# A change to a kernel

A Trainium2 kernel in raw Bass. Each change is traced through the code before it is run; then its result is given, and at the end why.

## The inputs

The reference program's inputs, by name, type and shape:

~~~text
L0_attn_x: float32 [4, 512, 512]
L0_attn_Wq: float32 [512, 512]
L0_attn_bq: float32 [512]
L0_attn_Wk: float32 [512, 512]
L0_attn_bk: float32 [512]
L0_attn_Wv: float32 [512, 512]
L0_attn_bv: float32 [512]
L0_attn_Wo: float32 [512, 512]
L0_attn_bo: float32 [512]
L0_ffn_gate_cp: float32 [8134]
L0_ffn_up_cp: float32 [8134]
L0_ffn_down_cp: float32 [8134]
~~~

## The kernel

This version passes the check below. Parts that the changes do not touch are left out, as marked.

~~~python
import math
from contextlib import ExitStack
import numpy as np
import concourse.bass as bass
from concourse import mybir
F32 = mybir.dt.float32
F32R = mybir.dt.float32r
F16 = mybir.dt.float16
BF16 = mybir.dt.bfloat16
U8 = mybir.dt.uint8
U32 = mybir.dt.uint32
ALU = mybir.AluOpType
# ... lines 13 to 15 left out
B, S, D = 4, 512, 512
H, HD = 16, 32
INTER = 2048
KC = D // P
HPC = P // HD
QT = S // P
# ... lines 22 to 47 left out
def tile_rows():
    t, seg = grid()
    phase = (t - seg).reshape(INTER, D)[:, 0]
    order = np.argsort(-phase, kind="stable").reshape(NG, P)
# ... lines 52 to 55 left out
def blend_shifted(at, step):
    out = np.zeros((4, 4, len(at)))
    for m in range(4):
        for d in range(m + 1):
            out[:, d] += CATMULL[:, m, None] * math.comb(m, d) * at ** (m - d) * step**d
# ... lines 61 to 70 left out
def weight_plan():
# ... lines 72 to 86 left out
    for g in range(NG):
        of, cols = 1 + g // 4, slice(g % 4 * P, (g % 4 + 1) * P)
        first = seg2[rows[g], 0]
        for p, (lo, hi) in enumerate(pieces(g)):
# ... lines 91 to 97 left out
            for d in range(4):
                factor[of, 4 * p + d, :, cols] = poly[:, d]
                index[of, 4 * p + d, :, cols] = s[None] + tap
        for r, h in enumerate(windows(g)):
            if h < D:
                s = seg2[rows[g], h]
                factor[of, MOM + r, :, cols] = blend(t2[rows[g], h] - s)
                index[of, MOM + r, :, cols] = s[None] + tap
# ... lines 106 to 108 left out
def moment_plan():
# ... lines 110 to 116 left out
    return basis.reshape(3, KC, P, P)
# ... lines 118 to 120 left out
def shape_constants():
    t, seg = grid()
    rows = tile_rows()
    factor, _ = weight_plan()
    basis = moment_plan()
    assert all((m, c) in BM_PAIRS or not basis[m, c].any() for m in range(3) for c in range(KC))
# ... lines 127 to 140 left out
    head = np.arange(P)[:, None] % HPC + HPC * np.arange(KC)
# ... lines 142 to 147 left out
def control_windows(points):
    _, index = weight_plan()
# ... lines 150 to 163 left out
def build_kernel(nc, x, wq, wk, wv, wo, bq, bk, bv, bo, cpts, c_factor, c_bases, c_mask, c_dist, c_ident, c_scale,
                 out):
    bases_d = nc.dram_tensor("bases_scratch", (P, BM_COLS + BD_COLS), F32, kind="Internal").ap()
# ... lines 167 to 169 left out
    xt_d = nc.dram_tensor("xt_scratch", (B * 2, XT_ROWS, S), F32, kind="Internal").ap()
    mom_d = nc.dram_tensor("moment_scratch", (B * 2, NG, MOM, S), F32, kind="Internal").ap()
    mid_d = nc.dram_tensor("mid_scratch", (B * QT, P, D), F32, kind="Internal").ap()
    x_t = x.rearrange("b (t p) d -> (b t) p d", p=P)
    out_t = out.rearrange("b (t p) d -> (b t) p d", p=P)
    with ExitStack() as outer:
        def sems(ctx, *names):
            return [ctx.enter_context(nc.semaphore(n)) for n in names]
        psum = [outer.enter_context(nc.psum_tensor(f"bank{i}", [P, 512], F32)) for i in range(8)]
        w_at = aligned(nc)
        w_room = outer.enter_context(nc.sbuf_tensor("w_room", [P, 2, 4, KC, D], F32R))
# ... lines 181 to 185 left out
        xt_room = outer.enter_context(nc.sbuf_tensor("xt_room", [P, 2, KC, S], F32R))
        v_room = outer.enter_context(nc.sbuf_tensor("v_room", [P, QT, D], F32))
        mask = v_room[:].rearrange("p a n -> p (a n)").bitcast(U8).rearrange("p (g n) -> p g n", g=NG)
        res_st = sems(outer, *[f"res_st{t}" for t in range(QT)])
# ... lines 190 to 199 left out
        stored = (res_st, xt_st)
# ... lines 201 to 208 left out
        def load_basis(sp):
            sp.wait_ge(bases_st, 64)
            sp.wait_ge(made[0], 4)
            sp.dma_start(bm_early[:].bitcast(F32).rearrange("p k e n -> p (k e n)"), moment_d).then_inc(bme_ld, 16)
# ... lines 213 to 258 left out
        def copy_across(eng, c):
            eng.wait_ge(made_lo[c], 2)
            for m in range(2):
# ... lines 262 to 265 left out
                for each in (wgu_hi, wgu_lo):
                    tiles = each[:, m, 4 * (c - 1):4 * c, :].rearrange("p g n -> p (g n)")
                    eng.dma_start(tiles[other].bitcast(F32), tiles[own].bitcast(F32)).then_inc(dup_ld[c], 16)
# ... lines 269 to 271 left out
            if part:
                return
            pad = xt_d[:, D:XT_ROWS, :].rearrange("a r n -> a (r n)").rearrange("a (k n) -> a k n", k=P // (2 * B))
            sp.dma_start(pad, c_zero.rearrange("(a k) n -> a k n", a=2 * B)).then_inc(pad_st, 16)
        first, projected = attention(nc, outer, sems, psum, w_room, v_room, xt_room, stored, lay_out,
                  (wq, wk, wv, wo), bq, bk, bv, c_dist, c_ident, c_scale, x_t, xt_d, mid_d, base,
                  (load_basis, load_chunk, load_mask, load_pieces, load_windows, load_moments, copy_across),
                  (taps_op, taps_high, taps_low), bm_early, (bme_ld, pad_st, mom_sv), mom_d)
        then = ffn(nc, outer, sems, psum, w_room, v_room, xt_room, w_at, stored, mask, factor, taps, bm_early,
            (mask_ld, made, made_lo, dup_ld, bd_ld, mom_sv, z_ld, zm_ld, chunk_ld),
            (wgu_hi, wgu_lo, bd, z, coef, in_lo), base, (load_pieces, load_windows, load_moments, copy_across),
            (taps_op, taps_high, taps_low), cpts, c_factor, moment_d, piece_d, xt_d, mom_d, mid_d, bo, out_t,
                   projected)
        block = outer.enter_context(nc.Block())
        @block.tensor
        def _(pe):
            first[0](pe)
            then[0](pe)
        @block.vector
        def _(dve):
            first[1](dve)
            then[1](dve)
        @block.scalar
        def _(act):
            first[2](act)
            then[2](act)
        @block.gpsimd
        def _(pool):
            first[3](pool)
            then[3](pool)
        @block.sync
        def _(sp):
# ... lines 304 to 315 stand in the diff
    kind, n = key
    if s < HALF:
        return -1 if kind == "o" or key == ("c", 3) else 0
    return 1 if kind in "xv" or (kind in "qk" and n < 2) else 0
def steps_keys(steps, before=True):
# ... lines 321 to 336 stand in the diff
        return 0, PJ_FIRST.index(key)
    n = at_end.index(key) if key in CARRIED and b == B - 1 else body.index(key)
    return (b if key in CARRIED else b - 1), len(PJ_FIRST) + n
def pj_use(key, b):
    times, rest = pj_before(key, b)
    return rest % 3, times * (len(PJ_BODY) // 3) + rest // 3
def pj_total(key, b):
    times, rest = pj_before(key, b, PJ_BODY_ENDS, PJ_LAST_ENDS)
    return times * len(PJ_BODY) + rest + 1
def back(b, s, n):
    if s - n >= H:
        return None
    if s - n >= 0:
        return b, s - n
    return (b - 1, s - n + H) if later(b) else None
def active(table, s, carry):
    return [key for key in table.get(s, []) if carry or place(key, s) == 0]
def attention(nc, ctx, sems, psum, w_room, v_room, xt_room, stored, lay_out, weights, bq, bk, bv,
              c_dist, c_ident, c_scale, x_t, xt_d, mid_d, base, loads, blends, bm_early, early, mom_d):
    load_basis, load_chunk, load_mask, load_pieces, load_windows, load_moments, copy_across = loads
    taps_op, taps_high, taps_low = blends
    bme_ld, pad_st, mom_sv = early
    sb = lambda n, s, dt: ctx.enter_context(nc.sbuf_tensor(n, s, dt))
    w_hi, w_lo = w_room[:, 0], w_room[:, 1]
    q_stack = sb("q_stack", [3 * HD, 2, HPC, S], F32R)
    k_stack = sb("k_stack", [3 * HD, 2, HPC, S], F32R)
    work = sb("work", [P, 3 * 2 * PROBS], F32)
    v_parts = sb("v_parts", [P, QT, H, VALUES], BF16)
    dist = sb("dist", [P, S], F32)
    bv_all = sb("bv_all", [P, D], F32)
    qk_full = sb("qk_full", [P, S], F32)
    assert aligned(nc) == base + 80 * 1024 + 256
    parts = sb("parts", [P, 4, S], F32R)
    ctx_sb = sb("ctx_sb", [P, 2, QT, P], F32)
    ctx_t = sb("ctx_t", [P, 2, KC, S], F32R)
    x_in = sb("x_in", [P, QT, D], F32)
# ... lines 373 to 375 left out
    b_qk = sb("b_qk", [P, 2, KC], F32)
    q_scale = sb("q_scale", [P, KC], F32)
    b_scaled = sb("b_scaled", [P, KC], F32)
# ... lines 379 to 381 left out
    stats = sb("stats", [P, QT, 6], F32)
# ... lines 383 to 395 left out
    x_ld = sems(ctx, *[f"x_ld{t}" for t in range(QT)])
# ... lines 397 to 401 left out
    res_st, xt_st = stored
    (ident_ld, const_ld, dist_ld, wh_ready, wl_ready, wl_pool, small_set,
     pj_full, ln_stats, ln_mv, ln_var, rstd_ready, xn_ready, xh_ready,
     full_ready, ql_ready, v_rest, v_mid, vh_ready, v_done, s_full, t_done, p_ready, hi_ready,
     lo_ready, pt_full, av_full, av_read, ctx_ready, ch_ready) = sems(
        ctx, "ident_ld", "const_ld", "dist_ld", "wh_ready", "wl_ready", "wl_pool", "small_set", "pj_full", "ln_stats", "ln_mv",
# ... lines 408 to 412 left out
        m, half = divmod(n, 2)
        return w[:, m, 2 * half:2 * half + 2, :]
    def attention_tensor(pe):
        def turn_x(b, t):
# ... lines 417 to 422 left out
            for c in range(KC):
                mm = pe.transpose(pj_bank[bank][:, c * P:(c + 1) * P], x_in[:, t, c * P:(c + 1) * P],
# ... lines 425 to 436 left out
        def project_qk(b, name, c, some=(0, 1, 2, 3)):
# ... lines 438 to 447 left out
            product(pj_bank[bank], [(w_hi[:, m, k, cols], w_lo[:, m, k, cols], xt_hi[:, k, :],
                                     xt_lo[:, k, :]) for k in range(KC)], some)
        def project_v(b, t, some=(0, 1, 2, 3)):
# ... lines 451 to 458 left out
            product(pj_bank[bank], [(xt_hi[:, k, rows], xt_lo[:, k, rows], w_hi[:, 2, k, :],
                                     w_lo[:, 2, k, :]) for k in range(KC)], some)
# ... lines 461 to 485 left out
        def weigh_values(b, s, i):
            if i == 0:
                if later(b) or s >= 1:
                    pe.wait_ge(av_read, H * b + s)
                if s % HALF == 0:
                    pe.wait_ge(v_done, 2 * QT * b + QT * (s // HALF + 1))
# ... lines 492 to 510 left out
        def project_out(b, q, some=(0, 1, 2, 3)):
            bank, used = pj_use(("o", q), b)
            if q == 0:
                c_bank, c_used = pj_use(("c", max(some) if len(some) < KC else KC - 1), b)
            if some[0] == 0:
                pe.wait_ge(pj_free[bank], used)
            if q == 0:
                pe.wait_ge(pj_free[c_bank], c_used + 1)
            if some[0] == 0:
                if q == 0:
                    if not later(b):
                        pe.wait_ge(wl_pool, 4)
            rows = slice(q * P, (q + 1) * P)
            product(pj_bank[bank], [(ctx_t[:, 0, c, rows], ctx_t[:, 1, c, rows],
                                     w_hi[:, 3, c, :], w_lo[:, 3, c, :]) for c in range(KC)], some)
        def moment(m):
            bank, used = pj_use(("m", m), B - 1)
            pe.wait_ge(pj_free[bank], used)
            if m == 0:
                pe.wait_ge(bme_ld, 16)
            some = [(n, c) for n, (of, c) in enumerate(BM_PAIRS) if of == m]
            for n, c in some:
                first, last = n == some[0][0], n == some[-1][0]
                pe.matmul(pj_bank[bank][:, :], bm_early[:, n, 0, :], xt_hi[:, c, :], start=first, stop=False)
                pe.matmul(pj_bank[bank][:, :], bm_early[:, n, 0, :], xt_lo[:, c, :], start=False, stop=False)
                mm = pe.matmul(pj_bank[bank][:, :], bm_early[:, n, 1, :], xt_hi[:, c, :], start=False, stop=last)
            mm.then_inc(pj_full, 1)
        def unit(b, s, key, some=(0, 1, 2, 3)):
            of, (kind, n) = b + place(key, s), key
            if kind in "qk":
                project_qk(of, kind, n, some)
            elif kind == "v":
                project_v(of, n, some)
            else:
                project_out(of, n, some)
# ... lines 546 to 552 stand in the diff
            for i in range(2):
                if weighed:
                    weigh_values(*weighed, i)
            for key in early:
                unit(b, s, key, (0, 1))
            for i in range(2, QT):
                if own:
                    scores(b, s, i)
            if turned:
                turn_probs(*turned, 0)
            for key in early:
                unit(b, s, key, (2,))
            if turned:
                turn_probs(*turned, 1)
            for i in range(2, QT):
                if weighed:
                    weigh_values(*weighed, i)
            for key in early if s != 2 else []:
                unit(b, s, key, (3,))
            for i in range(2, QT):
                if turned:
                    turn_probs(*turned, i)
            if s == 3 and carry:
                project_out(b - 1, 0, (3,))
            for key in rest:
                unit(b, s, key)
            for key in turns:
                (turn_x if key[0] == "x" else turn_ctx)(b + place(key, s), key[1])
        for t in range(QT):
# ... lines 582 to 588 stand in the diff
            step(0, s, False)
        for b in range(1, B):
            for s in range(HALF, H):
                step(b - 1, s, True)
            for s in range(HALF):
                step(b, s, True)
        for s in range(HALF, H + 3):
            step(B - 1, s, False)
            if s in MOMENTS:
                moment(MOMENTS[s])
            if s > H:
                project_out(B - 1, s - H - 1, (0, 1, 2))
        turn_ctx(B - 1, KC - 1)
        for q in range(2):
            project_out(B - 1, q, (3,))
# ... lines 604 to 613 stand in the diff
                dve.bn_aggr(meanvar[:, t, :], stats[:, t, :]).then_inc(ln_mv, 1)
            dve.wait_ge(ln_mv, QT * b + tiles[-1] + 1)
            two = slice(tiles[0], tiles[-1] + 1)
            dve.tensor_scalar(varp[:, two], meanvar[:, two, 1], EPS, None, ALU.add).then_inc(ln_var, 1)
        def norm_apply(b, t):
            if t % 2 == 0:
                dve.wait_ge(rstd_ready, 2 * b + t // 2 + 1)
            dve.tensor_scalar(x_in[:, t, :], x_in[:, t, :], meanvar[:, t, 0:1], rstd[:, t:t + 1],
                              ALU.subtract, ALU.mult).then_inc(xn_ready, 1)
        def x_low(b, t):
            bank, _ = pj_use(("x", t), b)
            rows = slice(t * P, (t + 1) * P)
            dve.wait_ge(xh_ready, QT * b + t + 1)
            if later(b) and t == 0:
                dve.wait_ge(xt_st, 32 * b)
            dve.tensor_tensor(xt_lo[:, :, rows], pj_bank[bank][:, :].rearrange("p (c n) -> p c n", c=KC),
                              xt_hi[:, :, rows].bitcast(F32), ALU.subtract).then_inc(pj_free[bank], 1)
        def v_take(b, t):
            bank, _ = pj_use(("v", t), b)
            dve.wait_ge(pj_full, pj_total(("v", t), b))
            if later(b) and t == 0:
                dve.wait_ge(v_done, 2 * QT * b)
            dve.tensor_tensor(v_full[:, t, :], pj_bank[bank][:, :], bv_all[:], ALU.add
                              ).then_inc(pj_free[bank], 1)
        def v_split(b, half, t):
            heads = slice(half * HALF, (half + 1) * HALF)
            full = v_full[:, t, :].rearrange("p (h d) -> p h d", h=H)[:, heads]
            n = 2 * QT * b + QT * half + t + 1
            dve.wait_ge(vh_ready, n)
            first, second, third = (v_parts[:, t, heads, 2 + part * HD:2 + (part + 1) * HD] for part in range(3))
            dve.tensor_tensor(full, full, first, ALU.subtract).then_inc(v_rest, 1)
            dve.wait_ge(v_rest, n)
            dve.tensor_copy(second, full).then_inc(v_mid, 1)
            dve.wait_ge(v_mid, n)
            dve.tensor_tensor(third, full, second, ALU.subtract).then_inc(v_done, 1)
        def bias_and_max(b, s, tiles):
            if (later(b) or s >= 2) and tiles[0] == 0:
                dve.wait_ge(lo_ready, H * b + s - 1)
            for i in tiles:
                n = (i + 1) * P
                dve.wait_ge(s_full, 64 * b + 4 * s + i + 1)
                dve.nop(nofuse=True)
# ... lines 656 to 665 left out
        def normalize(b, s):
# ... lines 667 to 673 left out
                              heads[:, :, 2:].rearrange("p q (t d) -> p q d t", t=3),
                              AX_X, ALU.add).then_inc(av_read, 1)
            dve.wait_ge(av_read, H * b + s + 1)
            if h == 0 and (later(b) or c >= 2):
                dve.wait_ge(pj_full, pj_total(("c", (c - 2) % KC), b if c >= 2 else b - 1))
            dve.tensor_tensor(ctx_sb[:, c % 2, :, h * HD:(h + 1) * HD], ctx_tmp[:, s % 2],
                              inv_sum[:, s % 2, :].unsqueeze(2).broadcast_to([P, QT, HD]),
                              ALU.mult).then_inc(ctx_ready, 1)
        def ctx_low(b, c):
            bank, _ = pj_use(("c", c), b)
            dve.wait_ge(ch_ready, KC * b + c + 1)
            dve.tensor_tensor(ctx_t[:, 1, c, :], pj_bank[bank][:, :], ctx_t[:, 0, c, :].bitcast(F32),
                              ALU.subtract).then_inc(pj_free[bank], 1)
        def add_residual(b, q):
            bank, _ = pj_use(("o", q), b)
            dve.wait_ge(pj_full, pj_total(("o", q), b))
            dve.wait_ge(res_ld[q], 16 * b + 16)
            dve.tensor_tensor(x_in[:, q, :], pj_bank[bank][:, :], x_in[:, q, :], ALU.add
                              ).then_inc(pj_free[bank], 1)
        def step(b, s, carry, carried):
            turned, weighed = back(b, s, 2), back(b, s, 3)
            last = (s - 1) % H
            before = b - 1 if s == 0 else b
            if s > H or (s == 0 and not later(b)):
                units = turns = []
            else:
                units = [(before + place(key, last), key) for key in active(UNITS, last, carried)]
                turns = [(before + place(key, last), key) for key in active(TURNS, last, carried)]
            if s < H:
                bias_and_max(b, s, (0, 1))
            for of, (kind, n) in units:
                if kind == "v":
# ... lines 706 to 711 stand in the diff
                v_split(b, 0, 0)
                v_split(b, 0, 1)
            if s == 3:
                for of, (_, c) in turns:
                    ctx_low(of, c)
            if turned:
                take_turned(*turned, 0)
                take_turned(*turned, 1)
            if weighed:
                normalize(*weighed)
            if turned:
                take_turned(*turned, 2)
            if carry and s == 9:
                norm_apply(b + 1, 0)
                norm_apply(b + 1, 1)
# ... lines 727 to 738 stand in the diff
                        v_split(b + 1, half, t)
                else:
                    v_split(b, half, t)
        def moment_low(m):
            bank, _ = pj_use(("m", m), B - 1)
            dve.wait_ge(mom_hi, m + 1)
            at = 2 * (m % 2)
            dve.tensor_tensor(parts[:, at + 1, :], pj_bank[bank][:, :], parts[:, at, :].bitcast(F32), ALU.subtract
                              ).then_inc(pj_free[bank], 1)
        def w_low(n):
            dve.wait_ge(wh_ready, n + 1)
# ... lines 750 to 757 stand in the diff
        x_low(0, 0)
        x_low(0, 1)
        w_low(1)
        x_low(0, 2)
        x_low(0, 3)
        dve.wait_ge(ident_ld, 16)
        dve.wait_ge(const_ld, 16 * 4)
        dve.memset(v_parts[:, :, :, 0:2].rearrange("p t h n -> p (t h) n"), 1.0).then_inc(small_set, 1)
        dve.tensor_copy(ident16[:], ident[:]).then_inc(small_set, 1)
        dve.tensor_tensor(b_scaled[:], b_qk[:, 0, :], q_scale[:], ALU.mult).then_inc(small_set, 1)
        w_low(2)
        w_low(3)
        bank, used = pj_use(("q", 0), 0)
        dve.wait_ge(pj_free[bank], used + 1)
# ... lines 772 to 778 stand in the diff
        for s in range(HALF):
            step(0, s, False, False)
        for b in range(1, B):
            for s in range(HALF, H):
                step(b - 1, s, True, s > HALF)
            for s in range(HALF):
                step(b, s, True, True)
                if b == B - 1 and s >= 4:
                    taps_op(dve, 0, s - 4)
        for s in range(HALF, H + 3):
            step(B - 1, s, False, False)
            if s - 1 in MOMENTS:
                moment_low(MOMENTS[s - 1])
            if s < HALF + 3:
                taps_op(dve, 0, s - 4)
            if s >= H - 4:
                taps_op(dve, 1, s - H + 4)
            if s == H + 1:
                dve.wait_ge(ql_ready, 8 * B)
                for m in range(2):
                    taps_low(dve, 0, m)
        ctx_low(B - 1, KC - 1)
        taps_op(dve, 2, 0)
        add_residual(B - 1, 0)
        for m in range(2):
            taps_low(dve, 1, m)
        add_residual(B - 1, 1)
        for n in range(1, 4):
            taps_op(dve, 2, n)
        add_residual(B - 1, 2)
        for n in range(4, 7):
            taps_op(dve, 2, n)
        add_residual(B - 1, 3)
    def attention_scalar(act):
        def x_high(b, t):
            bank, _ = pj_use(("x", t), b)
            act.wait_ge(pj_full, pj_total(("x", t), b))
            if later(b) and t == 0:
                act.wait_ge(xt_st, 32 * b)
            act.copy(xt_hi[:, :, t * P:(t + 1) * P],
                     pj_bank[bank][:, :].rearrange("p (c n) -> p c n", c=KC)).then_inc(xh_ready, 1)
        def qk_high(b, name, c):
            m = "qk".index(name)
            bank, _ = pj_use((name, c), b)
            scale = q_scale[:, c:c + 1] if m == 0 else 1.0
            bias = b_scaled[:, c:c + 1] if m == 0 else b_qk[:, 1, c:c + 1]
# ... lines 825 to 831 left out
            elif later(b):
# ... lines 833 to 835 left out
        def v_high(b, half, t):
            heads = slice(half * HALF, (half + 1) * HALF)
            if half == 0:
                bank, used = pj_use(("v", t), b)
                act.wait_ge(pj_free[bank], used + 1)
            if (later(b) or half) and t == 0:
                if later(b):
                    act.wait_ge(av_full, H * (b - 1) + HALF * (half + 1))
            act.copy(v_parts[:, t, heads, 2:2 + HD],
                     v_full[:, t, :].rearrange("p (h d) -> p h d", h=H)[:, heads]).then_inc(vh_ready, 1)
        def exponentials(b, s):
            for i in range(QT):
                act.wait_ge(t_done, 64 * b + 4 * s + i + 1)
                tile = probs[:, s % 2, OFF[i]:OFF[i] + (i + 1) * P]
                e = act.activation(tile, tile, ACT.Exp, bias=neg_max[:, s % 2, i:i + 1],
                                   scale=-1.0)
            e.then_inc(p_ready, 1)
        def probs_high(b, s):
            act.wait_ge(p_ready, H * b + s + 1)
            if later(b) or s >= 2:
                act.wait_ge(pt_full, 4 * (H * b + s - 1))
            act.copy(probs16[:, s % 2, 0, :], probs[:, s % 2, :]).then_inc(hi_ready, 1)
        def take_turned(b, s, i):
            n = 2 * (i + 1) * P
            act.wait_ge(pt_full, 4 * (H * b + s) + i + 1)
            if later(b) or s >= 2:
                act.wait_ge(av_full, H * b + s - 1)
            act.copy(probs_t[:, s % 2, 2 * OFF[i]:2 * OFF[i] + n],
                     pt_bank[i % 2][:, 0:n]).then_inc(pt_free[i % 2], 1)
        def ctx_high(b, c):
            bank, _ = pj_use(("c", c), b)
            act.wait_ge(pj_full, pj_total(("c", c), b))
            act.copy(ctx_t[:, 0, c, :], pj_bank[bank][:, :]).then_inc(ch_ready, 1)
        def step(b, s, carry):
# ... lines 870 to 875 stand in the diff
            for key in active(UNITS, s, carry):
                if key[0] in "qk":
                    qk_high(b + place(key, s), *key)
# ... lines 879 to 887 stand in the diff
            act.wait_ge(pj_full, pj_total(("m", m), B - 1))
            if m < 2:
                act.wait_ge(stacked[m][(KC - 1) % 2], 2 * STACK * B)
            else:
                act.wait_ge(mom_sv[0], 32)
            act.copy(parts[:, 2 * (m % 2), :], pj_bank[bank][:, :]).then_inc(mom_hi, 1)
        def w_high(n):
            act.wait_ge(w_ld[n % 3], 16 * (n // 3 + 1))
            act.copy(w_piece(w_hi, n), w_raw[:, n % 3]).then_inc(wh_ready, 1)
        act.dma_start(ident[:], c_ident).then_inc(ident_ld, 16)
        w_high(0)
        x_high(0, 0)
        x_high(0, 1)
        w_high(1)
        x_high(0, 2)
        x_high(0, 3)
        for n in range(2, 6):
            w_high(n)
        act.wait_ge(const_ld, 16 * 4)
        act.wait_ge(small_set, 4)
        qk_high(0, "q", 0)
        w_high(6)
        qk_high(0, "k", 0)
        w_high(7)
        for t in range(2):
            v_high(0, 0, t)
        qk_high(0, "q", 1)
        for s in range(HALF):
            step(0, s, False)
        for b in range(1, B):
            for s in range(HALF, H):
                step(b - 1, s, True)
            for s in range(HALF):
                step(b, s, True)
        for s in range(HALF, H + 3):
            step(B - 1, s, False)
            if s in MOMENTS:
                moment_high(MOMENTS[s])
            if s == H:
                act.wait_ge(t_done, 4 * H * B)
                taps_high(act, 0)
            if s == H + 2:
                copy_across(act, 0)
                act.wait_ge(s_full, 4 * H * B)
                taps_high(act, 1)
        ctx_high(B - 1, KC - 1)
        act.activation(warm[:], ident[0:1, 0:1], ACT.Silu)
        copy_across(act, 1)
    def attention_gpsimd(pool):
        def inverse_std(b, n):
            two = slice(2 * n, 2 * n + 2)
            pool.wait_ge(ln_var, 2 * b + n + 1)
            pool.tensor_tensor(rstd[:, two], varp[:, two], minus_half[:, two], ALU.pow
                               ).then_inc(rstd_ready, 1)
        def qk_low(b, name, c):
            m = "qk".index(name)
            bank, used = pj_use((name, c), b)
            pool.wait_ge(pj_free[bank], used + 1)
            pool.tensor_tensor(parts[:, 2 * m + 1, :], qk_full[:], parts[:, 2 * m, :].bitcast(F32),
                               ALU.subtract).then_inc(ql_ready, 1)
        def probs_low(b, s):
            pool.wait_ge(hi_ready, H * b + s + 1)
            pool.tensor_tensor(probs16[:, s % 2, 1, :], probs[:, s % 2, :], probs16[:, s % 2, 0, :],
# ... lines 951 to 964 stand in the diff
        for n in range(4, 6):
            pool.wait_ge(wh_ready, n + 1)
            pool.tensor_tensor(w_piece(w_lo, n), w_raw[:, n % 3], w_piece(w_hi, n).bitcast(F32),
                               ALU.subtract).then_inc(wl_pool, 1)
        qk_low(0, "k", 0)
        for n in range(6, W_PIECES):
            pool.wait_ge(wh_ready, n + 1)
            pool.tensor_tensor(w_piece(w_lo, n), w_raw[:, n % 3], w_piece(w_hi, n).bitcast(F32),
                               ALU.subtract).then_inc(wl_pool, 1)
        qk_low(0, "q", 1)
        for s in range(HALF):
            step(0, s, False, False)
        for b in range(1, B):
            for s in range(HALF, H):
                step(b - 1, s, True, s > HALF)
            for s in range(HALF):
                step(b, s, True, True)
        for s in range(HALF, H + 1):
            step(B - 1, s, False, False)
    def attention_sync(sp):
        def load_x(b, t):
            sp.dma_start(x_in[:, t, :], rows_of(x_t, QT * b + t)).then_inc(x_ld[t], 16)
        def store_xt(b):
            bank, used = pj_use(("x", QT - 1), b)
            sp.wait_ge(pj_free[bank], used + 1)
            sp.nop(nofuse=True)
            for e, part in enumerate((xt_hi, xt_lo)):
                sp.dma_start(rows_of(xt_d, 2 * b + e)[0:D].rearrange("(c p) n -> p c n", p=P),
                             part[:].bitcast(F32)).then_inc(xt_st, 16)
        def stack(b, c):
            if later(b) or c >= 2:
                sp.wait_ge(s_full, 64 * b + 16 * (c - 1))
                sp.nop(nofuse=True)
            for m, stacks in ((0, q_stack), (1, k_stack)):
                sp.wait_ge(ql_ready, 8 * b + 2 * c + m + 1)
                sp.nop(nofuse=True)
                for role, low in enumerate(((0, 1, 0), (0, 0, 1))[m]):
# ... lines 1002 to 1007 stand in the diff
            bank, used = pj_use(("o", q), b)
            sp.wait_ge(pj_free[bank], used + 1)
            sp.nop(nofuse=True)
            sp.dma_start(rows_of(mid_d, QT * b + q), x_in[:, q, :]).then_inc(res_st[q], 16)
        def load_piece(n):
            m, half = divmod(n, 2)
            if n >= 7:
                sp.wait_ge(wl_pool, n - 6)
            elif n >= 3:
                sp.wait_ge(wl_ready, n - 2)
            src = weights[m].rearrange("(c p) n -> p c n", p=P)
            sp.dma_start(w_raw[:, n % 3], src[:, 2 * half:2 * half + 2, :]).then_inc(w_ld[n % 3], 16)
        for t in range(QT):
            load_x(0, t)
        for n in range(2):
            load_piece(n)
        for room, values in ((b_qk[:, 0, :], bq), (b_qk[:, 1, :], bk), (q_scale[:], c_scale),
                             (bv_all[:], bv.partition_broadcast(P))):
            sp.dma_start(room, values).then_inc(const_ld, 16)
        load_piece(2)
        sp.dma_start(dist[:], c_dist).then_inc(dist_ld, 16)
        for n in range(3, W_PIECES):
            load_piece(n)
        stack(0, 0)
# ... lines 1032 to 1040 stand in the diff
            for q in range(QT):
                sp.wait_ge(pj_full, pj_total(("x", q), b))
                sp.nop(nofuse=True)
                load_residual(b - 1, q)
            store_xt(b)
            stack(b, 0)
            if b == 1:
                lay_out(sp, 1)
            stack(b, 1)
            if b == 1:
                lay_out(sp, 2)
            if b == B - 1:
                sp.wait_ge(pj_full, pj_total(("v", QT - 1), b))
                load_chunk(sp, 0)
            store_sum(b - 1, 0)
            stack(b, 2)
            if b == 1:
# ... lines 1058 to 1070 stand in the diff
        sp.wait_ge(v_done, 2 * QT * B)
        load_mask(sp)
        for m in range(3):
            bank, used = pj_use(("m", m), B - 1)
            sp.wait_ge(pj_free[bank], used + 1)
            per = 8 if m < 2 else 4
            for e in range(2):
                sp.dma_start(mom_d[2 * (B - 1) + e, :, 8 * m:8 * m + per, :],
                             parts[0:NG * per, 2 * (m % 2) + e, :].bitcast(F32)).then_inc(mom_sv[m % 2], 16)
        sp.wait_ge(lo_ready, H * B)
        load_pieces(sp, 0)
        sp.wait_ge(pt_full, QT * H * B)
        sp.wait_ge(xt_st, 32 * B)
        sp.wait_ge(pad_st, 16)
        for g in range(4):
            load_windows(sp, 0, g)
        sp.wait_ge(mom_sv[0], 64)
        sp.wait_ge(mom_sv[1], 32)
        load_moments(sp, 0, 0)
        load_pieces(sp, 1)
        for q in range(QT):
            store_sum(B - 1, q)
    ended = [0, 0, 0]
    for q in range(QT):
        bank, used = pj_use(("o", q), B - 1)
        ended[bank] = max(ended[bank], used + 1)
    return (attention_tensor, attention_vector, attention_scalar, attention_gpsimd, attention_sync), (pj_free, ended)
BATCHES = [B - 1, *range(B - 1)]
STEPS = B * NG
LAG = 2
def ffn_order():
    order = [("gen", 0, 0, 1), ("gen", 1, 0, 1)]
    turn = 0
# ... lines 1104 to 1130 left out
def pair_of(kind, n, half=0):
    return next(p for what, m, h, p in ORDER if (what, m, h) == (kind, n, half))
def ffn(nc, ctx, sems, psum, w_room, v_room, xt_room, w_at, stored, mask, factor, taps, bm_early, early, rooms, base,
        loads, blends, cpts, c_factor, moment_d, piece_d, xt_d, mom_d, mid_d, bo, out_t, projected):
    mask_ld, made, made_lo, dup_ld, bd_ld, mom_sv, z_ld, zm_ld, chunk_ld = early
# ... lines 1136 to 1154 left out
    res_st, xt_st = stored
# ... lines 1156 to 1168 left out
    def ffn_tensor(pe):
# ... lines 1170 to 1172 left out
        def room_for(at):
# ... lines 1174 to 1176 left out
            kind, n, half, _ = before
            if kind == "gu":
                pe.wait_ge(inner_ready, n + 1)
            elif kind == "gen":
# ... lines 1181 to 1183 left out
        def moments(t, half, pair):
# ... lines 1185 to 1188 left out
            for i, m in enumerate(MOM_TILES[half]):
                some = [(n, c) for n, (of, c) in enumerate(BM_PAIRS) if of == m]
# ... lines 1191 to 1233 left out
        for at, (kind, n, half, p) in enumerate(ORDER):
            if kind == "down":
# ... lines 1236 to 1239 left out
            if kind == "gu" and n == 0:
                projection_banks((0, 1))
            room_for(at)
            if kind == "mom":
                moments(n, half, pairs[p])
            elif kind == "gen":
# ... lines 1246 to 1248 left out
    def ffn_scalar(act):
# ... lines 1250 to 1288 left out
        for kind, n, half, _ in ORDER[2:]:
            if kind == "gu":
# ... lines 1291 to 1296 left out
            elif kind == "gen":
                down_start(n)
                down_high(n)
            elif kind == "mom":
                moment_high(n, half)
    def ffn_vector(dve):
# ... lines 1303 to 1309 left out
        def merge(g):
            if g == 0:
                dve.wait_ge(mask_ld, 16)
                dve.nop(nofuse=True)
            dve.wait_ge(start_read, g + 1)
            dve.nop(nofuse=True)
# ... lines 1316 to 1336 left out
        for kind, n, half, _ in ORDER[2:]:
            if kind == "gu":
# ... lines 1339 to 1347 left out
            elif kind == "gen":
                merge(n)
                down_low(n)
            elif kind == "mom":
# ... lines 1352 to 1371 left out
    def ffn_sync(sp):
# ... lines 1373 to 1380 left out
        def store_moment(t, m):
            n, b = 3 * t + m, BATCHES[t]
            sp.wait_ge(mom_lo, n - 2)
            sp.nop(nofuse=True)
# ... lines 1385 to 1402 left out
        def load_mid(t):
            for i in range(QT):
                if t:
                    sp.wait_ge(out_st[i], 16 * t)
                    sp.nop(nofuse=True)
                sp.dma_start(resid[:, i, :], mid_d[QT * BATCHES[t] + i]).then_inc(mid_ld[i], 16)
        def store_out(t):
            for i in range(QT):
                sp.wait_ge(sum_ready, QT * t + i + 1)
                sp.nop(nofuse=True)
# ... lines 1413 to 1422 left out
        for q in range(QT):
            sp.wait_ge(res_st[q], 16 * B)
# ... lines 1425 to 1465 left out
def kernel(**inputs):
# ... lines 1467 to 1470 left out
    for n in ("Wq", "Wk", "bq", "bk"):
        w = arrays[n]
        arrays[n] = np.ascontiguousarray(w.reshape(-1, KC, HPC, HD).swapaxes(2, 3).reshape(w.shape))
    for n in ("bq", "bk"):
        arrays[n] = np.ascontiguousarray(arrays[n].reshape(KC, P).T)
# ... lines 1476 to 1478 left out
    args = [nc.dram_tensor(n, arrays[n].shape, mybir.dt.from_np(arrays[n].dtype), kind="ExternalInput").ap()
            for n in order]
    result = nc.dram_tensor("result", (B, S, D), F32, kind="ExternalOutput").ap()
# ... lines 1482 to 1484 left out
~~~

## The check

Each version is built for the chip and then run in the instruction-level simulator with its race detector on. The run must end, and the outputs must be finite and agree with the reference within bounds. A version can fail by a data race, a semaphore race, a deadlock, NaN or inf, wrong values, a read of memory that it has not written, or a refusal by the build. The simulator fills memory that was never written with NaN and refuses most reads of bytes that still belong to an earlier tile.

## Change 1, to the kernel above

~~~diff
--- before.py
+++ after.py
@@ -304,12 +304,12 @@
             first[4](sp)
             then[4](sp)
 HALF = H // 2
-UNITS = {0: [("k", 1)], 1: [("q", 2)], 2: [("o", 0)], 3: [("k", 2)], 4: [("o", 1)], 5: [("o", 2)], 6: [("o", 3)],
-         7: [("q", 3)], 8: [("k", 3)], 11: [("v", 0), ("q", 0)], 12: [("k", 0)], 13: [("v", 1), ("q", 1)],
-         14: [("v", 2)], 15: [("v", 3)]}
+UNITS = {0: [("k", 1)], 1: [("v", 3)], 2: [("o", 0)], 3: [("q", 2)], 4: [("k", 2)], 5: [("o", 1)], 6: [("o", 2)],
+         7: [("o", 3)], 8: [("q", 3)], 9: [("k", 3)], 10: [("v", 0)], 11: [("q", 0)], 12: [("k", 0)], 13: [("v", 1)],
+         14: [("q", 1)], 15: [("v", 2)]}
 TURNS = {2: [("c", 3)], 7: [("c", 0)], 9: [("x", 0), ("x", 1)], 10: [("x", 2), ("x", 3)], 11: [("c", 1)],
          15: [("c", 2)]}
-SPLITS = {13: [(0, 0)], 14: [(0, 1)], 1: [(0, 2)], 2: [(0, 3)], 4: [(1, 0)], 5: [(1, 1)], 6: [(1, 2)], 7: [(1, 3)]}
+SPLITS = {13: [(0, 0)], 15: [(0, 1)], 1: [(0, 2)], 2: [(0, 3)], 4: [(1, 0)], 5: [(1, 1)], 6: [(1, 2)], 7: [(1, 3)]}
 def slope(h):
     return 2.0 ** (-8.0 / H * (h + 1))
 def place(key, s):
@@ -321,16 +321,16 @@
     return [key for s in steps for key in UNITS.get(s, []) + TURNS.get(s, []) if before or place(key, s) == 0]
 W_PIECES = 8
 STACK = 16 * ROLES
-PJ_FIRST = [("x", t) for t in range(QT)] + [("q", 0), ("k", 0)] + [("v", t) for t in range(QT)] + [("q", 1)] + (
+PJ_FIRST = [("x", t) for t in range(QT)] + [("q", 0), ("k", 0)] + [("v", t) for t in range(3)] + [("q", 1)] + (
     steps_keys(range(HALF), before=False))
 PJ_BODY = steps_keys([*range(HALF, H), *range(HALF)])
 PJ_BODY_ENDS = list(PJ_BODY)
 PJ_BODY_ENDS.remove(("o", 0))
 PJ_BODY_ENDS.insert(PJ_BODY_ENDS.index(("c", 3)) + 1, ("o", 0))
 MOMENTS = {12: 0, 13: 1, 14: 2}
-PJ_LAST = [("k", 3), ("c", 1), ("m", 0), ("m", 1), ("m", 2), ("c", 2), ("o", 0), ("o", 1), ("c", 3), ("o", 2), ("o", 3)]
-PJ_LAST_ENDS = [("k", 3), ("c", 1), ("m", 0), ("m", 1), ("m", 2), ("c", 2), ("c", 3)] + [("o", t) for t in range(QT)]
-CARRIED = [("k", 3)] + [("c", c) for c in range(1, KC)] + [("o", t) for t in range(QT)] + [
+PJ_LAST = [("q", 3), ("k", 3), ("c", 1), ("m", 0), ("m", 1), ("m", 2), ("c", 2), ("o", 0), ("o", 1), ("c", 3), ("o", 2), ("o", 3)]
+PJ_LAST_ENDS = [("q", 3), ("k", 3), ("c", 1), ("m", 0), ("m", 1), ("m", 2), ("c", 2), ("c", 3)] + [("o", t) for t in range(QT)]
+CARRIED = [("q", 3), ("k", 3)] + [("c", c) for c in range(1, KC)] + [("o", t) for t in range(QT)] + [
     ("m", m) for m in range(3)]
 def pj_before(key, b, body=PJ_BODY, at_end=PJ_LAST):
     if not later(b) and key in PJ_FIRST:
@@ -546,7 +546,7 @@
         def step(b, s, carry):
             own, turned, weighed = back(b, s, 0), back(b, s, 2), back(b, s, 3)
             units, turns = active(UNITS, s, carry), active(TURNS, s, carry)
-            early, rest = ([], units) if s == 3 else (units[:1], units[1:])
+            early, rest = ([], units) if s in (3, 10) else (units[:1], units[1:])
             for i in range(2):
                 if own:
                     scores(b, s, i)
@@ -582,7 +582,7 @@
             turn_x(0, t)
         project_qk(0, "q", 0)
         project_qk(0, "k", 0)
-        for t in range(QT):
+        for t in range(3):
             project_v(0, t)
         project_qk(0, "q", 1)
         for s in range(HALF):
@@ -604,10 +604,10 @@
         for q in range(2, QT):
             project_out(B - 1, q)
     def attention_vector(dve):
-        def norm_stats(b, tiles):
-            for t in tiles:
-                dve.wait_ge(x_ld[t], 16 * b + 16)
-                dve.bn_stats(stats[:, t, :], x_in[:, t, :]).then_inc(ln_stats, 1)
+        def tile_stats(b, t):
+            dve.wait_ge(x_ld[t], 16 * b + 16)
+            dve.bn_stats(stats[:, t, :], x_in[:, t, :]).then_inc(ln_stats, 1)
+        def pair_stats(b, tiles):
             dve.wait_ge(ln_stats, QT * b + tiles[-1] + 1)
             dve.nop(nofuse=True)
             for t in tiles:
@@ -706,6 +706,9 @@
                     v_take(of, n)
                 elif kind == "o" and n > 0:
                     add_residual(of, n)
+            if s in (10, 11):
+                for of, (_, n) in turns:
+                    x_low(of, n)
             if s < H:
                 bias_and_max(b, s, (2, 3))
             if not later(b) and s == 0:
@@ -727,12 +730,19 @@
             if carry and s == 10:
                 norm_apply(b + 1, 2)
                 norm_apply(b + 1, 3)
-            for of, (kind, n) in turns if s != 3 else []:
+            for of, (kind, n) in turns if s not in (3, 10, 11) else []:
                 (x_low if kind == "x" else ctx_low)(of, n)
             if carry and s == 3:
                 add_residual(b - 1, 0)
-            if carry and s in (8, 9):
-                norm_stats(b + 1, (2 * s - 16, 2 * s - 15))
+            if s == HALF - 1 and b < B - 1:
+                tile_stats(b + 1, 0)
+                tile_stats(b + 1, 1)
+                pair_stats(b + 1, (0, 1))
+            if carry and s == HALF:
+                tile_stats(b + 1, 2)
+            if carry and s == HALF + 1:
+                tile_stats(b + 1, 3)
+                pair_stats(b + 1, (2, 3))
             for half, t in SPLITS.get(s, []):
                 if s >= HALF:
                     if carry:
@@ -750,8 +760,10 @@
             dve.tensor_tensor(w_piece(w_lo, n), w_raw[:, n % 3], w_piece(w_hi, n).bitcast(F32),
                               ALU.subtract).then_inc(wl_ready, 1)
         dve.memset(minus_half[:], -0.5).then_inc(small_set, 1)
-        norm_stats(0, (0, 1))
-        norm_stats(0, (2, 3))
+        for n in range(2):
+            for t in (2 * n, 2 * n + 1):
+                tile_stats(0, t)
+            pair_stats(0, (2 * n, 2 * n + 1))
         for t in range(QT):
             norm_apply(0, t)
         w_low(0)
@@ -772,7 +784,7 @@
         dve.tensor_tensor(parts[:, 1, :], qk_full[:], parts[:, 0, :].bitcast(F32), ALU.subtract
                           ).then_inc(ql_ready, 1)
         dve.wait_ge(dist_ld, 16)
-        for t in range(QT):
+        for t in range(3):
             v_take(0, t)
         dve.wait_ge(wl_pool, 4)
         dve.wait_ge(wl_ready, 4)
@@ -870,6 +882,8 @@
             turned = back(b, s, 2)
             if s < H:
                 exponentials(b, s)
+                if s == 2:
+                    v_high(b, 0, 3)
                 probs_high(b, s)
             if turned:
                 take_turned(*turned, 3)
@@ -879,9 +893,10 @@
             for key in active(TURNS, s, carry):
                 (x_high if key[0] == "x" else ctx_high)(b + place(key, s), key[1])
             for half, t in SPLITS.get((s + 1) % H, []) if s < H else []:
-                if s >= HALF - 1 and carry and half == 0:
-                    v_high(b + 1, half, t)
-                elif s < HALF - 1:
+                if s >= HALF - 1 and half == 0:
+                    if carry:
+                        v_high(b + 1, half, t)
+                elif s < HALF - 1 and (half, t) != (0, 3):
                     v_high(b, half, t)
         def moment_high(m):
             bank, _ = pj_use(("m", m), B - 1)
@@ -951,14 +966,16 @@
                                ALU.subtract).then_inc(lo_ready, 1)
         def step(b, s, carry, carried):
             halved = back(b, s, 1)
-            if carry and s in (9, 10):
-                inverse_std(b + 1, s - 9)
-            if halved:
-                probs_low(*halved)
+            if carry and s == 8:
+                inverse_std(b + 1, 0)
+            if carry and s == 10:
+                inverse_std(b + 1, 1)
             if s < H and (s or later(b)):
                 for key in active(UNITS, (s - 1) % H, carried):
                     if key[0] in "qk":
                         qk_low(b + place(key, s - 1), *key)
+            if halved:
+                probs_low(*halved)
         pool.wait_ge(small_set, 1)
         inverse_std(0, 0)
         inverse_std(0, 1)
@@ -1002,6 +1019,11 @@
                     sp.dma_start(
                         stacks[role * HD:(role + 1) * HD, c % 2].rearrange("d h n -> d (h n)").bitcast(F32),
                         parts[:, 2 * m + low, :].bitcast(F32)).then_inc(stacked[m][c % 2], 16)
+        def room_for_x(b, q):
+            sp.wait_ge(res_st[q], 16 * b)
+            sp.nop(nofuse=True)
+            if b < B - 1:
+                load_x(b + 1, q)
         def load_residual(b, q):
             sp.dma_start(x_in[:, q, :], rows_of(x_t, QT * b + q)).then_inc(res_ld[q], 16)
         def store_sum(b, q):
@@ -1032,9 +1054,9 @@
         store_xt(0)
         stack(0, 1)
         stack(0, 2)
+        for t in range(QT):
+            load_x(1, t)
         for b in range(1, B):
-            for t in range(QT):
-                load_x(b, t)
             stack(b - 1, 3)
             if b == 1:
                 lay_out(sp, 0)
@@ -1058,13 +1080,12 @@
                 lay_out(sp, 3)
             for q in range(1, QT):
                 store_sum(b - 1, q)
-            for q in range(QT):
-                sp.wait_ge(res_st[q], 16 * b)
-            sp.nop(nofuse=True)
+                room_for_x(b, q - 1)
+            room_for_x(b, QT - 1)
+        load_basis(sp)
         stack(B - 1, 3)
         sp.wait_ge(pj_full, pj_total(("k", KC - 1), B - 1))
         load_chunk(sp, 1)
-        load_basis(sp)
         load_chunk(sp, 2)
         for q in range(QT):
             load_residual(B - 1, q)
~~~

### Trace

1. Hunks in order.
 - Tables: UNITS moves v3 to 1, q2 to 3, k2 to 4, o1/o2/o3 to 5/6/7, q3 to 8, k3 to 9, v0 to 10, q0 to 11, v2 to 15. SPLITS moves (0,1) to 15.
 - Bank order: PJ_FIRST takes three v tiles; PJ_LAST, PJ_LAST_ENDS and CARRIED gain q3. These feed `pj_free` and `pj_full` counts on three banks.
 - PE: `early` is empty at s=10 too; three `project_v` calls before the steps.
 - DVE: stats split into `tile_stats` and `pair_stats` (stats, meanvar, varp, `ln_stats`, `ln_mv`, `ln_var`), moved to steps 7, 8, 9. `x_low` moved ahead of the second `bias_and_max` at 10 and 11. Startup does three `v_take`.
 - ACT: `v_high(b, 0, 3)` inside step 2; split conditions reshaped.
 - Pool: `inverse_std` at 8 and 10; `qk_low` before `probs_low`.
 - SP: `room_for_x` waits `res_st[q]` and loads x of b+1 into `x_in`; `load_x(1, t)` hoisted; `load_basis` earlier.

2. Does the bank arithmetic hold? PJ_BODY has 16 units and 8 turns, 24 entries, so each trip adds 8 uses per bank. The body order is q3 0, k3 1, x0 2, x1 3, v0 4, x2 5, x3 6, q0 7, c1 8, k0 9, v1 10, q1 11, v2 12, c2 13, k1 14, v3 15, o0 16, c3 17, q2 18, k2 19, o1 20, o2 21, o3 22, c0 23. PJ_FIRST has 4+2+3+1 plus k1, v3, q2, k2, c0, which is 15. PE issues batch 0 in the same order. q3 of batch b runs in trip b, as CARRIED says. PJ_LAST starts with q3, k3, matching steps 8 and 9 without carry. The numbering is consistent.

3. Is the o0 ending right? At s=3 `early` is empty, and `project_out(b - 1, 0, (3,))` comes before `rest`, here q2. PJ_BODY_ENDS puts o0 directly after c3, ahead of q2. It agrees.

4. xt overwrite: k3 now runs at 9, the step that turns x0 and x1 of b+1. k3 is the early unit and all its pieces precede the turns on PE. `x_high` waits `pj_full` for x0, and MATMULs complete in program order, so k3 has finished reading xt before ACT writes. `x_low` follows through `xh_ready`.

5. v3 of batch 0: PE makes it in step 1; DVE step 2 has last=1 and calls `v_take`, incrementing `pj_free`. ACT step 2 calls `v_high(0, 0, 3)` after `exponentials(0, 2)`, whose `t_done` comes from `bias_and_max` ahead in DVE step 2. DVE then runs `v_split(0, 0, 3)` at the end of step 2, waiting `vh_ready` 4. ACT's increments are t0, t1, t2, t3: SPLITS entry 2 is skipped by `(half, t) != (0, 3)`. PE needs `v_done` 4 in step 3. That progresses.

6. Stats for batch 1: DVE step(0, 7) waits `x_ld[0]` and `x_ld[1]` at 32. SP issues `load_x(1, t)` after `stack(0, 2)`, which needs `ql_ready` 6 and `s_full` 16. k2 is projected at step 4 and its low part comes in Pool step 5, so the load is issued in time. Pool step 8 then does `inverse_std(1, 0)`, ahead of DVE `norm_apply` at 9. `inverse_std(1, 1)` at Pool step 10 waits `ln_var` 4 from DVE step 9, and DVE uses it at 10. No cycle in batch 0.

7. Stats for batch 2 depend on SP's loop b=1. After `store_sum(0, q)` for q=1,2,3 comes `room_for_x(1, q - 1)`, so `load_x(2, 0)` needs o1 of batch 0 added, `load_x(2, 1)` needs o2, and `load_x(2, 2)` needs o3. DVE step(1, 6) adds o1 (last=5), and step(1, 7) adds o2 (last=6) before its two `tile_stats`. Both carry `carried` True, so these two loads arrive.

8. Who adds o3 of batch 0? PE projects it in step(1, 7). DVE should take it in the next step, with last=7. That call is `step(b - 1, s, True, s > HALF)` with b=2, s=8: `s > HALF` is 8 > 8, False. So `carried` is False.

 The list is `units = [(before + place(key, last), key) for key in active(UNITS, last, carried)]`, and `active` keeps a key only `if carry or place(key, s) == 0`. For ("o", 3) at s=7, `return -1 if kind == "o" ...` gives -1. The key is dropped, and units is empty. In the old table step 7 held ("q", 3), place 0, and o3 sat at 6, handled by step 7 with `carried` True. The new table moved o3 into the one step whose carried flag is False.

9. Could another line call it? Step 3 adds only o0 of b-1; the tail's `add_residual` calls are all for batch B - 1. Step 9 looks at last=8, which holds q3. Nothing adds o3 of batch 0.

10. Numbers: o3 of batch 0 has times 0, rest 15+22=37, giving bank 1, used 12. `store_sum(0, 3)` does `sp.wait_ge(pj_free[bank], used + 1)`, i.e. 13. The missing `add_residual` is that 13th increment. Bank 1's next user is k3 of batch 1: times 1, rest 16, used 8+5=13. Its increment would be the 14th in order, and could it fill in for the missing one? Its wait lines in `project_qk` are left out.

11. The answer does not need them. DVE step(1, 8, True, False) ends with `if carry and s == HALF: tile_stats(b + 1, 2)`, which waits `x_ld[2]` at 16*2+16=48. The third load of that slot is `load_x(2, 2)`, issued by `room_for_x(1, 2)` only after SP passes `store_sum(0, 3)`. SP waits `pj_free[1]` at 13. Any other increment of bank 1 would come from k3 of batch 1, whose `pj_free` increment is in the left-out part of `qk_high`. If PE follows the same bank rule as `project_out`, it waits 13 for k3 and is stuck too. So SP, DVE and PE wait on each other.

12. Were that PE wait absent, k3 could overwrite an unread o3. The `used` count exists for exactly that wait, and `project_out` and `moment` both print it, so that wait is likely there.

13. Remaining places. Pool's `carried` flag is also `s > HALF`, but it selects only q and k units; at last=7 there are none now, and q3 is taken at 9 with True. Moving `load_basis` before `stack(B - 1, 3)` puts the bm_early write after waits for `bases_st` and `made[0]`; those producers are left out. `x_low` at 10 and 11 depends on ACT's previous step, which needs nothing later from DVE.

14. Weighing: batch 0 runs through cleanly. In batch 1 step 8, DVE never performs the residual add for o3 of batch 0, the bank is never released, and SP never loads x tile 2 of batch 2 that DVE waits for. This is certain on every schedule and is expected to stop the run before any output exists. Forecast: deadlock.

Verdict before the run: it deadlocks (chance of passing: 3 in 100).

### Result

The version deadlocked.

~~~text
DeadlockException: Deadlock detected!
simulate(): machine quiescent with 38 timeline(s) still parked — deadlock:
  core 0 I-10841: parked on SemWait { wait: SyncWait { sync_type: semaphore, id: 188, ant_name: Some("ln_var"), wait_mode: sem_ge_imm, wait_value: Some(6), wait_reg: None }, receive_overhead_ns: 35 }
  core 0 I-11269: parked on SemWait { wait: SyncWait { sync_type: semaphore, id: 166, ant_name: Some("pj_free1"), wait_mode: sem_ge_imm, wait_value: Some(13), wait_reg: None }, receive_overhead_ns: 0 }
  core 0 I-1897: parked on SemWait { wait: SyncWait { sync_type: semaphore, id: 166, ant_name: Some("pj_free1"), wait_mode: sem_ge_imm, wait_value: Some(13), wait_reg: None }, receive_overhead_ns: 29 }
[cut]
~~~

## Trying a fix

Step 8 found it: both `pj_free1` waits at 13 match o3 of batch 0; `ln_var` 6 is Pool's `inverse_std(2, 1)`. The message is cut. At `HALF`, DVE's `carried` must be true once an earlier batch exists, including its tail call; Pool finds no q or k unit there.

~~~diff
--- before.py
+++ after.py
@@ -793,5 +793,5 @@
         for b in range(1, B):
             for s in range(HALF, H):
-                step(b - 1, s, True, s > HALF)
+                step(b - 1, s, True, s > HALF or b > 1)
             for s in range(HALF):
                 step(b, s, True, True)
@@ -799,5 +799,5 @@
                     taps_op(dve, 0, s - 4)
         for s in range(HALF, H + 3):
-            step(B - 1, s, False, False)
+            step(B - 1, s, False, s == HALF)
             if s - 1 in MOMENTS:
                 moment_low(MOMENTS[s - 1])
~~~

DVE now adds o3 of batches 0 and 1 in the loop and of batch 2 in the tail, each in the step after PE projects it; the call with `b` = 1 still skips a batch that does not exist. The later bank uses then follow in order. What remains open is what the hang hid: the waits left out of `project_v` for v0 ahead of x2 in batches 2 and 3, and the room that the earlier `load_basis` writes. A pass is more likely than not. Chance of passing: 74 in 100.

The patched version passed the check.

The run confirms that the add of o3 was the fault and that no further one stood behind it in the simulator; the patched version was not run on a chip. The patch cures the fault and gives up nothing of the change. The two hunks ran only together, so neither is proven alone. The flag could also be worked out inside `step`. The left-out waits in `project_v` remain unseen.

## Why change 1 failed

A wait for a count needs every increment that makes it up, so a step that handles the previous batch's unit must do so wherever that batch exists; code and message show it. The passing kernel had `("q", 3)`, place 0, at step 7 and o3 at 6, which was taken with `carried` True. The Trainium skill, on its page "Debugging Trainium Hangs", names unsatisfiable semaphore waits among the usual causes of a hang, so a chip would be expected to hang too.

The trace in hindsight. The forecast was right, and steps 8 and 9 decided it. One slip stands in step 1: it lists q0 as moved to 11, where it already stood, and leaves out q1's move from 13 to 14; the forecast does not rest on it. Step 11's account of the tensor engine rested on left-out wait lines in `project_qk`, but its opening words, that the answer does not need them, hold: even without the tensor engine's wait the increment of k3 comes from ACT behind `exponentials(1, 9)`, whose `t_done` needs DVE past step 8, so it could not have stood in for the missing one. The two `pj_free1` waits at 13 likely settle that the tensor engine waits there for k3, which closes the overwrite doubt of step 12. The left-out producers of `bases_st` and `made[0]` in step 13 did not stop the patched version, which keeps the earlier `load_basis`.

To carry over. When a schedule table moves work of the previous batch to another step, evaluate every consumer's filter flag at the exact step that handles the new entry, including the loop's first and last trips, and count that each bank use still gets its release.
